# A change to a kernel

A Trainium2 kernel in raw Bass. Each change is traced through the code before it is run; then its result is given, and at the end why.

## The inputs

The reference program's inputs, by name, type and shape:

~~~text
L0_attn_x: float32 [4, 2048, 512]
L0_attn_log_tau: float32 [64]
L0_attn_log_dt: float32 []
L0_attn_mix: float32 [512, 64]
L0_attn_D: float32 [512]
L0_attn_norm1_w: float32 [512]
L0_attn_norm1_b: float32 [512]
L0_attn_norm2_w: float32 [512]
L0_attn_norm2_b: float32 [512]
L0_attn_fc1_w: float32 [2048, 512]
L0_attn_fc1_b: float32 [2048]
L0_attn_fc2_w: float32 [512, 2048]
L0_attn_fc2_b: float32 [512]
L0_ffn_w_freq_real: float32 [512, 512]
L0_ffn_w_freq_imag: float32 [512, 512]
L0_ffn_bias: float32 [512]
~~~

## The kernel

This version passes the check below. Parts that the changes do not touch are left out, as marked.

~~~python
from contextlib import ExitStack
import numpy as np
import concourse.bass as bass
from concourse import mybir
ALU = mybir.AluOpType
ACT = mybir.ActivationFunctionType
F32 = mybir.dt.float32
F16 = mybir.dt.float16
I32 = mybir.dt.int32
BF16 = mybir.dt.bfloat16
AX_X = mybir.AxisListType.X
AX_XY = mybir.AxisListType.XY
RMAX = bass.bass_isa.ReduceOp.max
P = 128
BATCH, TIME, C, HID, NST = 4, 2048, 512, 2048, 64
KC = C // P
HC = HID // P
TILES = BATCH * TIME // P
PER_BATCH = TIME // P
GT = 4
GROUPS = TILES // GT
PAIRS = GROUPS // 2
# ... lines 23 to 25 left out
QUADS = GROUPS // 4
# ... lines 27 to 33 left out
REG = 8192
def broadcast_rows(ap, n, parts=P):
    return bass.AP(tensor=ap.tensor, offset=0, ap=[[0, parts], [1, n]])
def build(nc, x, wr, wi, ffn_bias, fc1t, fc2t, fc1b, fc2b, n1w, n1b, n2w, n2b, dskip, mixt, log_tau, log_dt,
# ... lines 38 to 42 left out
    w1_dram = nc.dram_tensor("w1_scratch", (P, 2 * KC * HID), F16, kind="Internal").ap()
    b1n_dram = nc.dram_tensor("b1n_scratch", (1, HID), F32, kind="Internal").ap()
    with ExitStack() as ctx:
        def sb(name, shape, dt):
            return ctx.enter_context(nc.sbuf_tensor(name, shape, dt))
        def sem(name):
            return ctx.enter_context(nc.semaphore(name))
# ... lines 50 to 53 left out
        m_parts = sb("m_parts", [P, 2, KC, C], F16)
# ... lines 55 to 68 left out
        va = sb("va", [P, 10, GT], F32)
# ... lines 70 to 72 left out
        peak_k = sb("peak_k", [P, KC], F32)
        n2ws = sb("n2ws", [P, KC], F32)
        sc = sb("sc", [P, 20 + HC], F32)
        bounds = sb("bounds", [P, 8], F32)
        ubias = sb("ubias", [P, GT], F32)
        b1n = sb("b1n", [P, HC], F32)
        b1p = sb("b1p", [P, HC], F32)
        colsb = sb("colsb", [P, HC + 2 * KC], F32)
        psum = ctx.enter_context(nc.psum_tensor("psum", [P, 8, 512], F32))
        xbuf = [area(i * GT * C, GT * C).rearrange("p (j c) -> p j c", j=GT) for i in range(4)]
        taps_flat = taps[:, :, :, :, :].rearrange("p r t s c -> p (r t s c)")
        one_block = P * 2 * OC
        zt = taps_flat[:, one_block:2 * one_block].rearrange("p (r s k t) -> p r s k t", r=2, s=2, k=KC)
        bias_parts = taps_flat[:, 0:C].bitcast(BF16)
        bias_rows = taps_flat[:, C:C + P].bitcast(BF16)
        bias_rest = taps_flat[:, 2 * C:4 * C].bitcast(F32)
        uring = taps_flat[:, 2 * one_block:4 * one_block].bitcast(F32).rearrange("p (r c) -> p r c", r=GT)
        u_pairs = area(REG, 4 * REG).rearrange("p (b c t) -> p b c t", b=BLOCKS, c=BLK)
        u_flat = area(REG, 4 * REG).bitcast(F16).rearrange("p (n s) -> p s n", s=2)
        pairs = [state_parts[:, :, :].rearrange("p i c -> p (i c)"), taps_flat[:, 2 * C:4 * C]]
# ... lines 93 to 97 left out
        wr_sb, wi_sb, at_re, at_im, m_full = [table(KC, C) for _ in range(5)]
        cos_sb, sin_sb = table(KC, HALF), table(KC, HALF)
# ... lines 100 to 103 left out
        wfull1 = area(3 * REG, REG).rearrange("p (k h) -> p k h", k=KC)
        wsplit = area(4 * REG, REG).bitcast(F16)
        wsplit_k = wsplit.rearrange("p (s k h) -> p s k h", s=2, k=KC)
# ... lines 107 to 120 left out
        w2_full = area(0, REG).rearrange("p (h n) -> p h n", h=HC)
        w2_peak_cols = sc[:, 20:20 + HC]
        w1_sb = area(0, REG).bitcast(F16).rearrange("p (s k h) -> p s k h", s=2, k=KC)
        w2_sb = area(REG, REG).bitcast(F16).rearrange("p (s h n) -> p s h n", s=2, h=HC)
        hid = area(2 * REG, REG).bitcast(F16).rearrange("p (s h t) -> p s h t", s=2, h=HC)
        def buffer(at):
            return area(at, GT * C).rearrange("p (j c) -> p j c", j=GT)
        at3, at4, size = 3 * REG, 4 * REG, GT * C
        rbuf = [buffer(at4), buffer(at3)]
        x2buf = [buffer(at3 + size), buffer(at3 + 2 * size)]
        ybuf = buffer(at4 + size)
        first_y, first_x1 = buffer(2 * REG), buffer(2 * REG + size)
        gt = area(at4 + 2 * size, size).bitcast(F16).rearrange("p (s k t) -> p s k t", s=2, k=KC)
        h32 = area(at4 + 3 * size, size).rearrange("p (r t) -> p r t", r=4)
# ... lines 135 to 140 stand in the diff
            return sc[:, i:i + 1]
        M_BANKS = (0, 4, 6, 0)
        S_U, S_K, S_W1, S_W2, S_H, S_M = range(6)
        C_Y, C_W1, C_2, C_M, C_MIX = range(8, 13)
        C_B = 13
        smalls_loaded = sem("smalls_loaded")
        table_loaded = [sem(f"{n}_loaded") for n in ("wr", "cos", "wi", "sin")]
        fc1_loaded = sem("fc1_loaded")
        w2_raw = [sem(f"w2_raw{i}") for i in range(8)]
        w2_high, w2_low = sem("w2_high"), sem("w2_low")
# ... lines 151 to 158 left out
        bounds_ready, gate, sp_gate = sem("bounds_ready"), sem("gate"), sem("sp_gate")
# ... lines 160 to 174 left out
        first_loaded = [sem(f"first_loaded{j}") for j in range(GT)]
        state_psum, state_scanned, state_mixed = sem("state_psum"), sem("state_scanned"), sem("state_mixed")
        state_high, state_low, state_zero = sem("state_high"), sem("state_low"), sem("state_zero")
        y_psum, y_staged = sem("y_psum"), sem("y_staged")
        y_stored = [[sem(f"y_stored{b}_{i}") for i in range(8 if b < 2 else 1)] for b in range(BLOCKS)]
        w1_loaded, fc2b_loaded = sem("w1_loaded"), sem("fc2b_loaded")
        yg_loaded = sem("yg_loaded")
        r_loaded = [sem("r_loaded0"), sem("r_loaded1")]
        out_stored = [sem("out_stored0"), sem("out_stored1")]
        xm_sum, xm_bn, xm_aggr, xm_var, xm_rstd, xm_coef = [sem(n) for n in
# ... lines 185 to 196 stand in the diff
            step(1, 0, 1)
            with eng.Fori(1, PAIRS - 1) as pair:
                step(2 * pair, pair, 0)
                step(2 * pair + 1, pair, 1)
            step(GROUPS - 2, PAIRS - 1, 0)
            step(GROUPS - 1, PAIRS - 1, 1)
        def low_half(j):
            return pairs[j % 2].rearrange("p (c s) -> p s c", s=2)[:, 0, :]
        def high_half(j):
            return pairs[j % 2].rearrange("p (c s) -> p s c", s=2)[:, 1, :]
        def is_first(g):
            return isinstance(g, int) and g == 0
        def in_drain(n):
            return isinstance(n, int) and n >= DRAIN
        def is_last(g):
            return isinstance(g, int) and g == GROUPS - 1
        def rows(dram, g):
            return dram[bass.ds(g * (GT * P), GT * P), :].rearrange("(j p) c -> p j c", j=GT)
        def each_tile(eng, slot):
# ... lines 216 to 224 left out
            for g in range(GROUPS - 4, GROUPS + LAG):
                step(g, g // 4, g % 4)
        X_RSTD, X_SHIFT = (1, 8), (2, 9)
        DRAIN = TILES - 7
        class Tile:
            def __init__(self, g, quad, q, j, d):
# ... lines 231 to 235 left out
                self.real = not isinstance(g, int) or 0 <= self.g < GROUPS
        def at_least(eng, semaphore, value):
            if not (isinstance(value, int) and value <= 0):
# ... lines 239 to 245 left out
        A_STEPS = ("exp ln e_taps e_out e_in e_tile at0 at1 at2 at3 high0 high1 m0 high2 m1 high3 m2 m3 "
                   "bias").split()
# ... lines 248 to 252 left out
        def _(sp):
# ... lines 254 to 261 left out
            sp.dma_start(colsb[:, 0:HC], fc1b).then_inc(smalls_loaded, 16)
            sp.dma_start(colsb[:, HC:HC + KC], n2w).then_inc(smalls_loaded, 16)
            sp.dma_start(colsb[:, HC + KC:HC + 2 * KC], n2b).then_inc(smalls_loaded, 16)
# ... lines 265 to 278 left out
            sp.wait_ge(prep_a, A["bias"])
# ... lines 280 to 290 left out
            def load(g, quad, q):
                sp.wait_ge(u_norm, 4 * g)
                sp.sem_inc(sp_gate, 1)
# ... lines 294 to 306 left out
            store(GROUPS - 4, QUADS - 1, 0)
            load(GROUPS - 4, QUADS - 1, 0)
            for q in range(1, 4):
                store(GROUPS - 4 + q, QUADS - 1, q)
# ... lines 311 to 357 left out
            sp.wait_ge(y_stored[2][0], 16 * 8)
            for j in range(GT):
                sp.dma_start(first_x1[:, j, :], x1_dram[j * P:(j + 1) * P, :]).then_inc(first_loaded[j], 16)
                sp.dma_start(first_y[:, j, 0:C - BLK], y_dram[j, :, 0:C - BLK]).then_inc(first_loaded[j], 16)
            load_w1(7)
            sp.wait_ge(y_staged, OBLOCKS)
            for i in range(8):
                store_y(BLOCKS - 1, i)
            def load_y(g):
                sp.dma_start(ybuf, y_dram[bass.ds(g * GT, GT), :, :].rearrange("j p c -> p j c"))\
# ... lines 368 to 385 stand in the diff
                sp.dma_start(out[at:at + P, :], x2buf[1][:, j, :]).then_inc(out_stored[1], 16)
            sp.wait_ge(out_stored[0], 16 * PAIRS)
            sp.wait_ge(out_stored[1], 16 * (PAIRS + GT - 1))
        @block.gpsimd
        def _(pool):
            pool.memset(peak[:, :], 0.0).then_inc(pool_set, 1)
            pool.memset(taps_zero, 0.0).then_inc(pool_set, 1)
            pool.memset(mhalf[:, :], -0.5).then_inc(pool_set, 1)
            pool.memset(onehot, 0.0).then_inc(pool_set, 1)
# ... lines 395 to 412 left out
            def x_power(g, q):
                pool.wait_ge(x_var, g + 1)
                at_least(pool, z_ready, 4 * (g - 1))
                power(va[:, X_RSTD[q % 2], :], va[:, 0, :], x_rstd)
# ... lines 417 to 425 left out
            def slot(g, quad, q, j):
                def weigh():
                    t = Tile(g, quad, q, j, -7)
                    if is_last(t.g):
# ... lines 430 to 432 left out
                    elif t.real and not in_drain(t.n):
# ... lines 434 to 438 left out
                draining = isinstance(g, int) and g >= GROUPS
# ... lines 440 to 442 left out
                if j == 0 and before.real:
                    pool.wait_ge(x1_var, before.g + 1)
                    power(va[:, 4, :], va[:, 3, :], x1_rstd)
                if j == 0 and after.real and not is_first(after.g):
                    x_power(after.g, after.q)
                if j == 1 and before.real:
                    pool.wait_ge(v_var, before.g + 1)
                    power(va[:, 6, :], va[:, 5, :], v_rstd)
# ... lines 451 to 479 left out
            def residual(g, par):
                pool.wait_ge(xm_var, g + 1)
                power(va[:, 1, :], va[:, 0, :], xm_rstd)
                for j in range(GT):
                    pool.wait_ge(r_sum, 4 * g + j + 1)
                    pool.tensor_tensor(rbuf[par][:, j, :], rbuf[par][:, j, :], fc2_bias, ALU.add)\
# ... lines 486 to 488 left out
            def step(g, pair, par):
                if not is_first(g):
                    for j in range(GT):
                        pool.wait_ge(z3_ready, 4 * (g - 1) + j + 1)
                        pool.tensor_tensor(x2buf[1 - par][:, j, :], x2buf[1 - par][:, j, :], half_bias[:, :],
                                           ALU.add).then_inc(x2b_ready, 1)
                if not is_last(g):
                    pool.wait_ge(z2_ready, 4 * g + 4)
                    residual(g + 1, 1 - par)
                pool.wait_ge(x2_var, g + 1)
                power(va[:, 4, :], va[:, 3, :], x2_rstd)
            each_group(pool, step)
            for j in range(GT):
                pool.wait_ge(z3_ready, 4 * (GROUPS - 1) + j + 1)
                pool.tensor_tensor(x2buf[1][:, j, :], x2buf[1][:, j, :], half_bias[:, :], ALU.add)\
                    .then_inc(x2b_ready, 1)
        @block.scalar
        def _(act):
# ... lines 507 to 509 left out
            act.activation(tmp_b, tmp_b, ACT.Ln, bias=1.0).then_inc(prep_a, 1)
            act.wait_ge(prep_v, V["dt"])
            act.wait_ge(pool_set, 9)
            act.activation(e_taps, steps, ACT.Exp, scale=neg_a[:, 64:65]).then_inc(prep_a, 1)
            act.activation(e_out, steps, ACT.Exp, scale=neg_a[:, 64:65], bias=neg_a[:, 64:65]).then_inc(prep_a, 1)
            act.activation(e_in, neg_a[:, 0:64], ACT.Exp, scale=left).then_inc(prep_a, 1)
            act.activation(e_tile, neg_a[:, 64:65], ACT.Exp, scale=float(P)).then_inc(prep_a, 1)
            for oc in range(KC):
# ... lines 518 to 521 left out
                act.activation(first_sb[:, 2 * (oc % 2), :], bank(b)[:, 0:HALF], ACT.Copy)
                act.activation(first_sb[:, 2 * (oc % 2) + 1, :], bank(b + 2)[:, 0:HALF], ACT.Copy)\
                   .then_inc(prep_a, 1)
            def m_even(i):
# ... lines 526 to 528 left out
                act.activation(even_sb[:, i % 2, :], bank(M_BANKS[i])[:, 0:HALF], ACT.Copy).then_inc(prep_a, 1)
            def w1_high(k):
                act.activation(wsplit_k[:, 0, k, :], wfull1[:, k, :], ACT.Copy, scale=n2ws[:, k:k + 1])\
# ... lines 532 to 541 left out
            def pair_up(t):
                if isinstance(t.n, int) and t.n == 0:
# ... lines 544 to 546 left out
                act.activation(u_pairs[:, :, :, bass.ds(t.n, 1)],
                               pairs[t.j % 2].bitcast(F32).rearrange("p (b c o) -> p b c o", b=BLOCKS, o=1),
                               ACT.Copy).then_inc(u_paired, 1)
            def slot(g, quad, q, j):
                t = Tile(g, quad, q, j, 1)
                if t.real:
                    act.wait_ge(zt_psum, t.n + 1)
                    at_least(act, ffn_psum, t.n - 1)
                    act.activation(zt[:, t.j % 2, 0, :, :].rearrange("p k t -> p (k t)"), bank(t.j % 2), ACT.Copy)\
                       .then_inc(zt_high, 1)
                t = Tile(g, quad, q, j, 2)
                if t.real:
                    act.wait_ge(x_coef, t.g + 1)
                    at_least(act, zt_psum, t.n - 3)
                    act.activation(ring[:, t.j, :], xbuf[t.q][:, t.j, :], ACT.Identity,
                                   scale=va[:, X_RSTD[t.q % 2], t.j:t.j + 1],
                                   bias=va[:, X_SHIFT[t.q % 2], t.j:t.j + 1]).then_inc(z_ready, 1)
# ... lines 564 to 567 left out
                if t.real:
# ... lines 569 to 573 left out
                    act.activation(high_half(t.j), uring[:, t.j, :], ACT.Copy).then_inc(u_high, 1)
                t = Tile(g, quad, q, j, -6)
                if t.real:
                    act.wait_ge(u_coef, t.g + 1)
                    at_least(act, u_low, t.n - 3)
                    act.activation(uring[:, t.j, :], xbuf[t.q][:, t.j, :], ACT.Identity,
                                   scale=va[:, 7, t.j:t.j + 1], bias=ubias[:, t.j:t.j + 1]).then_inc(u_norm, 1)
                if isinstance(g, int) and (g, j) == (1, 0):
                    act.wait_ge(prep_pe, E["bias3"])
                    act.activation(b1n_row.rearrange("o (b n) -> o b n", b=4), psum[0:1, 4:8, :], ACT.Copy)\
                       .then_inc(prep_a, 1)
            each_tile(act, slot)
            pair_up(Tile(GROUPS - 1, QUADS - 1, 3, GT - 1, 0))
            def state_part(o, i):
# ... lines 588 to 591 left out
                act.activation(dst, src, ACT.Copy).then_inc(state_high, 1)
            def stage_y(blk, o, i):
                act.wait_ge(y_psum, o + 1)
                stage = area(blk * REG, REG).rearrange("p (t c) -> p c t", c=BLK)
                act.activation(stage[:, bass.ds((o - blk * (BLK // OC)) * OC, OC), :],
                               bank(4 + i).rearrange("p (c t) -> p c t", c=OC), ACT.Copy, scale=scale(C_Y))\
                   .then_inc(y_staged, 1)
            def w2_high_part(h):
                act.activation(w2_sb[:, 0, bass.ds(h, 1), :], w2_full[:, bass.ds(h, 1), :], ACT.Copy,
                               scale=scale(S_W2)).then_inc(w2_high, 1)
# ... lines 602 to 615 left out
            quad_of_eights(0, 0, False)
            for blk, a, b in ((0, 1, 4), (1, 4, 8), (2, 8, SPLIT)):
                with act.Fori(a, b) as q:
                    quad_of_eights(blk, q, False)
            for q in range(SPLIT, SPLIT + 4):
                quad_of_eights(q // 4, q, True)
            with act.Fori(SPLIT + 4, OBLOCKS // 4 - 1) as q:
                quad_of_eights(3, q, False)
            quad_of_eights(3, OBLOCKS // 4 - 1, False, last=True)
            def z2(g, j):
# ... lines 626 to 650 stand in the diff
                    if not (is_first(g) and hc < 4):
                        act.wait_ge(h_low, HC * g + hc - 3)
                    act.activation(h32[:, hc % 4, :],
                                   bank(hc % 2), ACT.Gelu, scale=scale(C_W1), bias=b1p[:, hc:hc + 1])\
# ... lines 655 to 672 stand in the diff
            def done(ins, name):
                count[0] += 1
                assert V[name] == count[0], name
                ins.then_inc(prep_v, 1)
                return ins
            def own(name):
                dve.wait_ge(prep_v, V[name])
            dve.wait_ge(smalls_loaded, 16 * N_SMALLS)
            done(dve.scalar_tensor_tensor(out=tmp_a, in0=logs, scalar=-1.0, in1=logs, op0=ALU.mult, op1=ALU.min),
                 "nx")
# ... lines 683 to 692 left out
            done(dve.scalar_tensor_tensor(out=from_state[0:NST, 1, :], in0=e_out[0:NST, :], scalar=big,
                                          in1=from_state[0:NST, 0, :], op0=ALU.mult, op1=ALU.subtract), "q_low")
# ... lines 695 to 698 left out
            for half in range(2):
                ins = dve.scalar_tensor_tensor(out=to_state[:, 1, half * NST:(half + 1) * NST], in0=e_in,
                                               scalar=big, in1=to_state[:, 0, half * NST:(half + 1) * NST],
                                               op0=ALU.mult, op1=ALU.subtract)
# ... lines 703 to 726 left out
            dve.tensor_scalar(scale(S_U), bounds[:, 4:5], 2.0 ** 14, None, ALU.mult)
            dve.tensor_scalar(scale(S_K), bounds[:, 5:6], 2.0 ** 14, None, ALU.mult)
            dve.tensor_scalar(scale(C_MIX), bounds[:, 5:6], 2.0 ** -16, None, ALU.mult)
            done(dve.tensor_scalar(scale(C_Y), bounds[:, 0:1], bounds[:, 1:2], 2.0 ** -28, ALU.mult, ALU.mult),
# ... lines 731 to 733 left out
            dve.tensor_scalar(w1s[:, :], w1s[:, :], scale(S_U), None, ALU.mult)
            done(dve.tensor_scalar(b1s[:, :], b1s[:, :], scale(S_U), None, ALU.mult), "vecs")
# ... lines 736 to 741 left out
            done(dve.scalar_tensor_tensor(out=k_out[:, :, 1, :], in0=k_psum, scalar=k_scale,
                                          in1=k_out[:, :, 0, :], op0=ALU.mult, op1=ALU.subtract), "k_low")
            done(dve.tensor_scalar(mix_s[:, :], mix_s[:, :], scale(C_MIX), None, ALU.mult), "mixw")
            def aggregate(chain, bn_done, aggr_done, g):
                dve.wait_ge(bn_done, g + 1)
                dve.sem_inc(gate, 1)
# ... lines 748 to 760 left out
            def x_variance(g):
                at_least(dve, x_rstd, g)
                variance(0, x_aggr, x_var, va[:, 0, :], g)
            def x_shift(g, q):
                dve.wait_ge(x_rstd, g + 1)
                dve.scalar_tensor_tensor(out=va[:, X_SHIFT[q % 2], :], in0=mv[:, 0, :, 0], scalar=-1.0,
                                         in1=va[:, X_RSTD[q % 2], :], op0=ALU.mult, op1=ALU.mult).then_inc(x_coef, 1)
            def a_transposed(oc):
                dve.wait_ge(prep_a, A[f"at{oc}"])
                b = 4 * (oc % 2)
                for dst, first, psum_term, sign in ((at_re, first_sb[:, 2 * (oc % 2), :], bank(b + 1), 1),
                                                    (at_im, first_sb[:, 2 * (oc % 2) + 1, :], bank(b + 3), -1)):
                    rest = dst[:, oc, C - 1:HALF - 1:-1]
                    if sign > 0:
                        dve.tensor_tensor(dst[:, oc, 0:HALF], first, psum_term[:, 0:HALF], ALU.add)
                        dve.tensor_tensor(rest, first[:, 1:HALF - 1], psum_term[:, 1:HALF - 1], ALU.subtract)
                    else:
                        dve.tensor_tensor(dst[:, oc, 0:HALF], first, psum_term[:, 0:HALF], ALU.subtract)
                        ins = dve.scalar_tensor_tensor(out=rest, in0=psum_term[:, 1:HALF - 1], scalar=-1.0,
                                                       in1=first[:, 1:HALF - 1], op0=ALU.mult, op1=ALU.subtract)
# ... lines 781 to 793 left out
            done(dve.tensor_tensor(peak_k[:, :], peak_k[:, :], colsb[:, HC:HC + KC], ALU.mult), "pkw")
# ... lines 795 to 799 left out
            dve.tensor_scalar(scale(C_W1), bounds[:, 0:1], 2.0 ** -14, None, ALU.mult)
            done(dve.tensor_scalar(n2ws[:, :], colsb[:, HC:HC + KC], bounds[:, 4:5], 2.0 ** 14, ALU.mult, ALU.mult),
# ... lines 802 to 805 left out
            def m_whole(i):
                dve.wait_ge(prep_a, A[f"m{i}"])
                odd = bank(M_BANKS[i] + 1)
                dve.tensor_tensor(m_full[:, i, 0:HALF], even_sb[:, i % 2, :], odd[:, 0:HALF], ALU.add)
                dve.tensor_tensor(m_full[:, i, C - 1:HALF - 1:-1], even_sb[:, i % 2, 1:HALF - 1],
                                  odd[:, 1:HALF - 1], ALU.subtract).then_inc(m_written, 1)
                dve.wait_ge(m_written, i + 1)
                done(peak_of(5 + i, m_full[:, i, :]), f"m{i}")
            def w1_low(k):
                dve.wait_ge(prep_a, A[f"high{k}"])
                done(dve.scalar_tensor_tensor(out=wsplit_k[:, 1, k, :], in0=wfull1[:, k, :],
                                              scalar=n2ws[:, k:k + 1], in1=wsplit_k[:, 0, k, :],
                                              op0=ALU.mult, op1=ALU.subtract), f"low{k}")
# ... lines 819 to 830 left out
            dve.tensor_scalar(scale(S_M), bounds[:, 4:5], 2.0 ** 14, None, ALU.mult)
            dve.tensor_scalar(scale(C_B), bounds[:, 4:5], 2.0 ** 14 * 2 * C, None, ALU.mult)
            done(dve.tensor_scalar(scale(C_M), bounds[:, 0:1], 2.0 ** -14 * 0.5 / C, None, ALU.mult), "scales2")
# ... lines 834 to 836 left out
            done(dve.tensor_scalar(m_flat[:, 0, :], m_src, scale(S_M), None, ALU.mult), "mhigh")
            own("mhigh")
            done(dve.scalar_tensor_tensor(out=m_flat[:, 1, :], in0=m_src, scalar=scale(S_M), in1=m_flat[:, 0, :],
                                          op0=ALU.mult, op1=ALU.subtract), "mlow")
            def v_variance(g, meanwhile):
                dve.wait_ge(x1_rstd, g + 1)
                dve.tensor_tensor(va[:, 5, :], mv[:, 1, :, 1], va[:, 4, :], ALU.mult).then_inc(v_var0, 1)
                at = bass.ds(4 * g, GT)
                dve.tensor_copy(alpha1[:, at], va[:, 4, :])
                dve.wait_ge(v_var0, 3 * g + 1)
                dve.tensor_tensor(va[:, 5, :], va[:, 5, :], va[:, 4, :], ALU.mult).then_inc(v_var0, 1)
                dve.scalar_tensor_tensor(out=beta1[:, at], in0=mv[:, 1, :, 0], scalar=-1.0, in1=va[:, 4, :],
# ... lines 849 to 851 left out
                dve.tensor_scalar(va[:, 5, :], va[:, 5, :], EPS, None, ALU.add).then_inc(v_var, 1)
            def u_coefs(g):
# ... lines 854 to 856 left out
                dve.tensor_tensor(va[:, 7, :], va[:, 4, :], va[:, 6, :], ALU.mult)
                dve.tensor_tensor(ubias[:, :], beta1[:, bass.ds(4 * g, GT)], va[:, 6, :], ALU.mult)\
                   .then_inc(u_coef, 1)
            def zt_low_part(t):
                if t.real:
                    dve.wait_ge(zt_high, t.n + 1)
                    dve.tensor_tensor(zt[:, t.j % 2, 1, :, :].rearrange("p k t -> p (k t)"), bank(t.j % 2),
                                      zt[:, t.j % 2, 0, :, :].rearrange("p k t -> p (k t)"), ALU.subtract)\
                       .then_inc(zt_low, 1)
            def u_low_part(t):
                if t.real:
                    dve.wait_ge(u_high, t.n + 1)
                    dve.tensor_tensor(low_half(t.j), uring[:, t.j, :], high_half(t.j), ALU.subtract)\
                       .then_inc(u_low, 1)
            def drained(t):
                if t.real and in_drain(t.n):
                    if is_last(t.g):
# ... lines 874 to 881 left out
            def split_bias():
                dve.tensor_scalar(bias_rest, half_bias[:, :], scale(C_B), None, ALU.mult).then_inc(bias_parted, 1)
                steps_done = 1
                for at, n in ((slice(0, P), 1), (slice(32, 64), 1), (slice(64, P), 2)):
                    for _ in range(n):
                        if at.start:
                            dve.wait_ge(bias_parted, steps_done)
                            dve.tensor_tensor(bias_rest[at, :], bias_rest[at, :], bias_parts[at, :], ALU.subtract)\
# ... lines 890 to 895 left out
            def slot(g, quad, q, j):
                before, after, later = [Tile(g, quad, q, j, d) for d in (-GT, GT, 2 * GT)]
                t = Tile(g, quad, q, j, -1)
                if t.real:
                    dve.wait_ge(ffn_psum, t.n + 1)
                    dve.scalar_tensor_tensor(out=xbuf[t.q][:, t.j, :], in0=bank(2 + t.j % 2), scalar=scale(C_M),
# ... lines 902 to 904 left out
                if isinstance(g, int) and (g, j) == (-1, 3):
# ... lines 906 to 912 left out
                if j == 0:
                    following = after.real and not is_first(after.g)
# ... lines 915 to 920 left out
                    if before.real:
                        variance(1, x1_aggr, x1_var, va[:, 3, :], before.g)
# ... lines 923 to 926 left out
                elif j == 1:
                    if after.real and not is_first(after.g):
# ... lines 929 to 941 left out
                if is_first(g) and j == 1:
# ... lines 943 to 947 left out
            def scan(o, i):
                dve.wait_ge(state_psum, o + 1)
                at_least(dve, state_low, o - 3)
                dve.tensor_tensor_scan(ring[:, i, :], carry[:, :], bank(i), 0.0, ALU.mult, ALU.add)\
                   .then_inc(state_scanned, 1)
            def low_part(o, i):
# ... lines 954 to 956 left out
                dve.tensor_tensor(dst, src, dst, ALU.subtract).then_inc(state_low, 1)
# ... lines 958 to 962 left out
            def w2_all_peaks():
                dve.wait_ge(w2_peaks, HC + 1)
                peak_of(9, w2_peak_cols)
                done(peak_of(10, b1p[:, :]), "peaks3")
            def w2_scales():
# ... lines 968 to 973 left out
                dve.tensor_scalar(scale(S_W2), bounds[:, 4:5], 2.0 ** 14, None, ALU.mult)
                dve.tensor_scalar(scale(S_H), bounds[:, 5:6], 2.0 ** 14, None, ALU.mult)
                done(dve.tensor_scalar(scale(C_2), bounds[:, 0:1], bounds[:, 1:2], 2.0 ** -28, ALU.mult,
                                       ALU.mult), "scales3")
                own("scales3")
            def w2_low_part(h):
                dve.wait_ge(w2_high, h + 1)
                dve.scalar_tensor_tensor(out=w2_sb[:, 1, bass.ds(h, 1), :], in0=w2_full[:, bass.ds(h, 1), :],
                                         scalar=scale(S_W2), in1=w2_sb[:, 0, bass.ds(h, 1), :],
                                         op0=ALU.mult, op1=ALU.subtract).then_inc(w2_low, 1)
            def quad_of_eights(q, first=False):
                for i in range(4):
# ... lines 986 to 988 left out
                    if isinstance(q, int) and PEAKS <= q < PEAKS + 4 and 4 * (q - PEAKS) + i >= 2:
# ... lines 990 to 994 left out
            dve.tensor_tensor(b1p[:, :], b1n[:, :], colsb[:, 0:HC], ALU.add).then_inc(w2_peaks, 1)
            for q in range(PEAKS, PEAKS + 4):
                quad_of_eights(q)
            for i in range(4):
                scan(4 * SPLIT + i, i)
                low_part(4 * SPLIT + i - 2, (i - 2) % 4)
                if i == 0:
                    w2_peak(HC - 2)
                    w2_peak(HC - 1)
# ... lines 1004 to 1017 left out
            def mixed(g, j, pair, par):
                y = first_y if is_first(g) else ybuf
                if is_first(g):
# ... lines 1021 to 1024 left out
                else:
                    if j == 0:
                        dve.wait_ge(yg_loaded, 16 * g)
                        dve.wait_ge(r_loaded[par], 16 * pair + 16 * par)
                    dve.scalar_tensor_tensor(out=y[:, j, :], in0=rbuf[par][:, j, :],
# ... lines 1030 to 1033 left out
                if j == GT - 1:
                    ins.then_inc(xm_bn, 1)
                    aggregate(0, xm_bn, xm_aggr, g)
                    variance(0, xm_aggr, xm_var, va[:, 0, :], g)
            def mixed_shift(g):
                dve.wait_ge(xm_rstd, g + 1)
                if not is_first(g):
                    dve.wait_ge(z2_ready, 4 * g)
                dve.scalar_tensor_tensor(out=va[:, 2, :], in0=mv[:, 0, :, 0], scalar=-1.0, in1=va[:, 1, :],
                                         op0=ALU.mult, op1=ALU.mult).then_inc(xm_coef, 1)
            def residual(g, j, par):
                y, x1 = (first_y, first_x1) if is_first(g) else (ybuf, rbuf[par])
# ... lines 1046 to 1060 stand in the diff
                                         op0=ALU.mult, op1=ALU.mult).then_inc(x2_coef, 1)
            def x3(g, j, par):
                dve.wait_ge(ffn2_psum, 4 * g + j + 1)
                dve.wait_ge(x2b_ready, 4 * g + j + 1)
                dve.scalar_tensor_tensor(out=x2buf[par][:, j, :], in0=bank(6 + j % 2), scalar=scale(C_M),
                                         in1=x2buf[par][:, j, :], op0=ALU.mult, op1=ALU.add)\
                   .then_inc(x3_ready, 1)
            for j in range(GT):
                dve.wait_ge(first_loaded[j], 32)
                dve.scalar_tensor_tensor(out=first_y[:, j, 0:C - BLK], in0=first_x1[:, j, 0:C - BLK],
                                         scalar=alpha1[:, j:j + 1], in1=first_y[:, j, 0:C - BLK],
                                         op0=ALU.mult, op1=ALU.add).then_inc(first_mixed, 1)
            dve.wait_ge(y_staged, OBLOCKS)
            dve.wait_ge(first_mixed, GT)
            for j in range(GT):
                mixed(0, j, 0, 0)
            mixed_shift(0)
# ... lines 1078 to 1084 stand in the diff
                for hc in range(HC):
                    dve.wait_ge(h_ready, HC * g + hc + 1)
                    dve.tensor_scalar(hid[:, 0, hc, :], h32[:, hc % 4, :], scale(S_H), None, ALU.mult)\
                       .then_inc(h_high, 1)
                    dve.wait_ge(h_high, HC * g + hc + 1)
# ... lines 1090 to 1097 stand in the diff
                        if hc == 6:
# ... lines 1099 to 1108 stand in the diff
                for j in range(GT):
                    dve.wait_ge(fc2_psum, 4 * g + j + 1)
                    dve.wait_ge(r_ready, 4 * g + j + 1)
                    dve.scalar_tensor_tensor(out=x2buf[par][:, j, :], in0=bank(4 + j % 2), scalar=scale(C_2),
                                             in1=rbuf[par][:, j, :], op0=ALU.mult, op1=ALU.add)\
                       .then_inc(x2_ready, 1)
                    dve.wait_ge(x2_ready, 4 * g + j + 1)
                    ins = dve.bn_stats(bn[:, 1, j, :], x2buf[par][:, j, :])
                ins.then_inc(x2_bn, 1)
                aggregate(1, x2_bn, x2_aggr, g)
# ... lines 1119 to 1129 stand in the diff
                if oc == 1:
                    pe.wait_ge(smalls_loaded, 16 * N_SMALLS)
                    pe.wait_ge(prep_a, A["e_taps"])
                    pe.wait_ge(pool_set, 12)
                    mix_c = mix_s[0:NST, :].rearrange("p (o c) -> p c o", c=OC)
                    drow_c = drow.rearrange("p (o c) -> p c o", c=OC)
                    for half in range(2):
                        at = slice(half * (P // 2), (half + 1) * (P // 2))
                        taps_psum = psum[0:OBLOCKS, 6 + half, :].rearrange("p (j c) -> p c j", c=OC)
                        for c in range(OC):
# ... lines 1140 to 1147 left out
                for i, (w, f) in enumerate(((wr_sb, cos_sb), (wi_sb, sin_sb), (wr_sb, sin_sb), (wi_sb, cos_sb))):
# ... lines 1149 to 1153 left out
                    for k in range(KC):
                        last = pe.matmul(bank(4 * (oc % 2) + i)[:, 0:HALF], w[:, k, oc * P:(oc + 1) * P],
                                         f[:, k, :], start=(k == 0), stop=(k == KC - 1))
# ... lines 1157 to 1159 left out
            for i in range(KC):
                if i == 3:
                    pe.wait_ge(prep_v, V["m0"])
                for odd, (a, f) in enumerate(((at_re, cos_sb), (at_im, sin_sb))):
                    for k in range(KC):
                        last = pe.matmul(bank(M_BANKS[i] + odd)[:, 0:HALF], a[:, k, i * P:(i + 1) * P],
                                         f[:, k, :], start=(k == 0), stop=(k == KC - 1))
                last.then_inc(prep_pe, 1)
            def bias(n):
                for k in range(KC):
                    last = pe.matmul(bank(4 + n)[0:1, :], colsb[:, HC + KC + k:HC + KC + k + 1],
                                     wfull1[:, k, n * C:(n + 1) * C], start=(k == 0), stop=(k == KC - 1))
                last.then_inc(prep_pe, 1)
            pe.wait_ge(prep_v, V["m1"])
            bias(0)
            bias(1)
            PASSES = ((0, 0), (0, 1), (1, 0))
            def transposes(dst, src, done):
                for k in range(KC):
                    last = pe.transpose(dst[:, k * P:(k + 1) * P], src[:, k * P:(k + 1) * P], ident[:, :])
                last.then_inc(done, 1)
            def ffn(dst, act_parts, done, bias=False, wait_for_bias=False):
                n = 0
                for k in range(KC):
                    for a, b in PASSES:
                        last = pe.matmul(dst, act_parts[:, a, k, :], m_parts[:, b, k, :], start=(n == 0),
                                         stop=(n == 3 * KC - 1 and not bias))
                        n += 1
                if bias:
# ... lines 1189 to 1194 left out
            def slot(g, quad, q, j):
                t = Tile(g, quad, q, j, 1)
                if t.real:
                    pe.wait_ge(z_ready, t.n + 1)
                    at_least(pe, zt_low, t.n - 1)
                    transposes(bank(t.j % 2), ring[:, t.j, :], zt_psum)
                t = Tile(g, quad, q, j, 0)
                if isinstance(t.n, int) and t.n == 0:
                    pe.wait_ge(prep_v, V["mlow"])
                if t.real:
# ... lines 1205 to 1207 left out
                    ffn(bank(2 + t.j % 2), zt[:, t.j % 2, :, :, :], ffn_psum, bias=True,
                        wait_for_bias=isinstance(t.n, int) and t.n == 0)
                if isinstance(g, int) and g == 0 and j in (0, 1):
                    bias(2 + j)
# ... lines 1212 to 1215 left out
            def states(o, i):
                at_least(pe, state_scanned, o - 3)
                for n, (a, b) in enumerate(PASSES):
                    last = pe.matmul(bank(i), to_state[:, a, :], u_part(o, b, 0, OC * TILES),
                                     start=(n == 0), stop=(n == 2))
                last.then_inc(state_psum, 1)
            def inside(o, i):
                at_least(pe, y_staged, o - 3)
                for c in range(OC):
                    for n, (a, b) in enumerate(PASSES):
                        pe.matmul(bank(4 + i)[:, c * TILES:(c + 1) * TILES], taps[:, i, :, a, c],
                                  u_part(o, b, c, TILES), start=(c == 0 and n == 0), stop=False,
                                  skip_group_check=True)
            def between(o, i):
                pe.wait_ge(state_high, o + 1)
                pe.wait_ge(state_low, o + 1)
                for part in range(2):
                    last = pe.matmul(bank(4 + i), from_state[:, part, :], state_parts[:, i % 2, :], start=False,
                                     stop=(part == 1), skip_group_check=True)
                last.then_inc(y_psum, 1)
            pe.wait_ge(u_paired, TILES)
            for o in range(3):
                states(o, o)
            pe.wait_ge(state_zero, 1)
            for o in range(OBLOCKS):
                if o + 3 < OBLOCKS:
                    states(o + 3, (o + 3) % 4)
                if o in (0, 2):
                    pe.wait_ge(taps_zeroed, 1 + o // 2)
# ... lines 1245 to 1284 stand in the diff
                    n = 0
                    for k in range(KC):
                        for a, b in PASSES:
                            last = pe.matmul(bank(hc % 2), w1_sb[:, a, k, hc * P:(hc + 1) * P], gt[:, b, k, :],
# ... lines 1289 to 1300 stand in the diff
                for j in range(GT):
                    if not (is_first(g) and j < 2):
                        pe.wait_ge(x2_ready, 4 * g + j - 1)
                    n = 0
                    for hc in range(HC):
                        if j == 0:
                            pe.wait_ge(h_low, HC * g + hc + 1)
                        for a, b in PASSES:
                            last = pe.matmul(bank(4 + j % 2), hid[:, a, hc, j * P:(j + 1) * P],
                                             w2_sb[:, b, hc, :], start=(n == 0), stop=(n == 3 * HC - 1))
                            n += 1
# ... lines 1312 to 1321 stand in the diff
    def get(name):
        return np.asarray(inputs["L0_" + name])
    def by_partition(v, n):
        return np.ascontiguousarray(v.reshape(n, P).T)
    turn = np.outer(np.arange(C), np.arange(C)) % C * (2 * np.pi / C)
    arrays = {
        "x": get("attn_x").reshape(TILES * P, C),
        "wr": get("ffn_w_freq_real"), "wi": get("ffn_w_freq_imag"), "ffn_bias": get("ffn_bias"),
        "fc1t": get("attn_fc1_w").T, "fc2t": get("attn_fc2_w").T,
        "fc1b": by_partition(get("attn_fc1_b"), HC), "fc2b": get("attn_fc2_b"),
        "n1w": get("attn_norm1_w"), "n1b": get("attn_norm1_b"),
        "n2w": by_partition(get("attn_norm2_w"), KC), "n2b": by_partition(get("attn_norm2_b"), KC),
# ... lines 1334 to 1346 left out
~~~

## The check

Each version is built for the chip and then run in the instruction-level simulator with its race detector on. The run must end, and the outputs must be finite and agree with the reference within bounds. A version can fail by a data race, a semaphore race, a deadlock, NaN or inf, wrong values, a read of memory that it has not written, or a refusal by the build. The simulator fills memory that was never written with NaN and refuses most reads of bytes that still belong to an earlier tile.

## Change 1, to the kernel above

~~~diff
--- before.py
+++ after.py
@@ -135,6 +135,8 @@
         z3t = area(at3 + 3 * size, size).bitcast(F16).rearrange("p (j s k t) -> p j s k t", j=GT, s=2, k=KC)
         fc2_bias = b1s[:, :]
         z3 = ring
+        z2_parts = taps_flat[:, 0:GT * 2 * C].rearrange("p (j s c) -> p j s c", j=GT, s=2)
+        z3_parts = taps_flat[:, GT * 2 * C:2 * GT * 2 * C].rearrange("p (j s c) -> p j s c", j=GT, s=2)
         def bank(i):
             return psum[:, i, :]
         def scale(i):
@@ -185,12 +187,14 @@
                                                             ("xm_sum", "xm_bn", "xm_aggr", "xm_var", "xm_rstd",
                                                              "xm_coef")]
         r_sum, r_ready, z2_ready = sem("r_sum"), sem("r_ready"), sem("z2_ready")
-        gt_psum, gt_high, gt_low = sem("gt_psum"), sem("gt_high"), sem("gt_low")
+        z2_high, z2_low = sem("z2_high"), sem("z2_low")
+        gt_turned = [sem(f"gt_turned{j}") for j in range(GT)]
         fc1_psum, h_ready, h_high, h_low = sem("fc1_psum"), sem("h_ready"), sem("h_high"), sem("h_low")
         fc2_psum, x2_ready = sem("fc2_psum"), sem("x2_ready")
         x2_bn, x2_aggr, x2_var, x2_rstd, x2_coef = [sem(n) for n in
                                                     ("x2_bn", "x2_aggr", "x2_var", "x2_rstd", "x2_coef")]
-        z3_ready, z3t_psum, z3t_high, z3t_low = [sem(n) for n in ("z3_ready", "z3t_psum", "z3t_high", "z3t_low")]
+        z3_ready, z3_high, z3_low = [sem(n) for n in ("z3_ready", "z3_high", "z3_low")]
+        z3t_turned = [sem(f"z3t_turned{j}") for j in range(GT)]
         x2b_ready, ffn2_psum, x3_ready = sem("x2b_ready"), sem("ffn2_psum"), sem("x3_ready")
         def each_group(eng, step):
             step(0, 0, 0)
@@ -368,18 +372,43 @@
                   .then_inc(yg_loaded, 16)
             def load_r(g, par):
                 sp.dma_start(rbuf[par], rows(x1_dram, g)).then_inc(r_loaded[par], 16)
+            def turn_z2(g, j):
+                sp.wait_ge(z2_low, 4 * g + j + 1)
+                sp.sem_inc(sp_gate, 1)
+                sp.dma_start_transpose(gt[:, :, :, j * P:(j + 1) * P].rearrange("p s k t -> p (s k) t"),
+                                       z2_parts[:, j, :, :].rearrange("p s c -> p (s c)")).then_inc(gt_turned[j], 16)
+            def turn_z3(g, j):
+                sp.wait_ge(z3_low, 4 * g + j + 1)
+                sp.sem_inc(sp_gate, 1)
+                if not is_first(g):
+                    sp.wait_ge(ffn2_psum, 4 * (g - 1) + j + 1)
+                sp.sem_inc(sp_gate, 1)
+                sp.dma_start_transpose(z3t[:, j, :, :, :].rearrange("p s k t -> p (s k) t"),
+                                       z3_parts[:, j, :, :].rearrange("p s c -> p (s c)")).then_inc(z3t_turned[j], 16)
+            for j in range(GT):
+                turn_z2(0, j)
             sp.wait_ge(y_stored[BLOCKS - 1][0], 16 * 8)
             def step(g, pair, par):
                 if not is_last(g):
-                    sp.wait_ge(gt_psum, 4 * g + 4)
+                    sp.wait_ge(z2_low, 4 * g + 4)
                     load_y(g + 1)
                     if not is_first(g):
                         sp.wait_ge(x2_ready, 4 * g)
                     load_r(g + 1, 1 - par)
                 if not is_first(g):
+                    for j in range(GT):
+                        turn_z3(g - 1, j)
+                if not is_last(g):
+                    sp.wait_ge(fc1_psum, HC * g + HC)
+                    sp.sem_inc(sp_gate, 1)
+                    for j in range(GT):
+                        turn_z2(g + 1, j)
+                if not is_first(g):
                     sp.wait_ge(x3_ready, 4 * g)
                     sp.dma_start(rows(out, g - 1), x2buf[1 - par]).then_inc(out_stored[1 - par], 16)
             each_group(sp, step)
+            for j in range(GT):
+                turn_z3(GROUPS - 1, j)
             for j in range(GT):
                 sp.wait_ge(x3_ready, TILES - GT + j + 1)
                 at = (TILES - GT + j) * P
@@ -626,25 +655,25 @@
                 act.wait_ge(xm_coef, g + 1)
                 act.wait_ge(r_sum, 4 * g + j + 1)
                 y = first_y if is_first(g) else ybuf
+                if not is_first(g):
+                    act.wait_ge(gt_turned[j], 16 * g)
+                act.activation(z2_parts[:, j, 0, :], y[:, j, :], ACT.Identity,
+                               scale=va[:, 1, j:j + 1], bias=va[:, 2, j:j + 1]).then_inc(z2_high, 1)
+                act.wait_ge(z2_high, 4 * g + j + 1)
                 act.activation(y[:, j, :], y[:, j, :], ACT.Identity,
                                scale=va[:, 1, j:j + 1], bias=va[:, 2, j:j + 1]).then_inc(z2_ready, 1)
-            def g_high(g, j):
-                act.wait_ge(gt_psum, 4 * g + j + 1)
-                act.activation(gt[:, 0, :, j * P:(j + 1) * P], bank(2 + j % 2).rearrange("p (k t) -> p k t", k=KC),
-                               ACT.Copy).then_inc(gt_high, 1)
             def z3_norm(g, par, j):
                 if j == 0:
                     act.wait_ge(x2_coef, g + 1)
+                if not is_first(g):
+                    act.wait_ge(z3t_turned[j], 16 * g)
+                    act.wait_ge(z3_low, 4 * (g - 1) + j + 1)
+                act.activation(z3_parts[:, j, 0, :], x2buf[par][:, j, :], ACT.Identity,
+                               scale=va[:, 4, j:j + 1], bias=va[:, 5, j:j + 1]).then_inc(z3_high, 1)
                 act.activation(z3[:, j, :], x2buf[par][:, j, :], ACT.Identity,
                                scale=va[:, 4, j:j + 1], bias=va[:, 5, j:j + 1]).then_inc(z3_ready, 1)
-            def z3_high(g, j):
-                act.wait_ge(z3t_psum, 4 * g + j + 1)
-                act.activation(z3t[:, j, 0, :, :].rearrange("p k t -> p (k t)"), bank(2 + j % 2), ACT.Copy)\
-                   .then_inc(z3t_high, 1)
             for j in range(GT):
                 z2(0, j)
-            for j in range(GT):
-                g_high(0, j)
             def step(g, pair, par):
                 for hc in range(HC):
                     act.wait_ge(fc1_psum, HC * g + hc + 1)
@@ -655,18 +684,11 @@
                        .then_inc(h_ready, 1)
                     if hc < GT and not is_first(g):
                         z3_norm(g - 1, 1 - par, hc)
-                    if hc in (3, 5, 7, 9) and not is_first(g):
-                        z3_high(g - 1, (hc - 3) // 2)
                     if 10 <= hc < 14 and not is_last(g):
                         z2(g + 1, hc - 10)
-                if not is_last(g):
-                    for j in range(GT):
-                        g_high(g + 1, j)
             each_group(act, step)
             for j in range(GT):
                 z3_norm(GROUPS - 1, 1, j)
-            for j in range(GT):
-                z3_high(GROUPS - 1, j)
         @block.vector
         def _(dve):
             count = [0]
@@ -1046,15 +1068,17 @@
                 dve.scalar_tensor_tensor(out=rbuf[par][:, j, :], in0=y[:, j, :],
                                          scalar=beta1[:, bass.ds(4 * g + j, 1)], in1=x1[:, j, :],
                                          op0=ALU.add, op1=ALU.add).then_inc(r_sum, 1)
-            def g_low(g, j):
-                dve.wait_ge(gt_high, 4 * g + j + 1)
-                dve.tensor_tensor(gt[:, 1, :, j * P:(j + 1) * P], bank(2 + j % 2).rearrange("p (k t) -> p k t", k=KC),
-                                  gt[:, 0, :, j * P:(j + 1) * P], ALU.subtract).then_inc(gt_low, 1)
-            def z3_low(g, j):
-                dve.wait_ge(z3t_high, 4 * g + j + 1)
-                dve.tensor_tensor(z3t[:, j, 1, :, :].rearrange("p k t -> p (k t)"), bank(2 + j % 2),
-                                  z3t[:, j, 0, :, :].rearrange("p k t -> p (k t)"), ALU.subtract)\
-                   .then_inc(z3t_low, 1)
+            def z2_split(g, j):
+                y = first_y if is_first(g) else ybuf
+                dve.wait_ge(z2_high, 4 * g + j + 1)
+                dve.wait_ge(z2_ready, 4 * g + j + 1)
+                dve.tensor_tensor(z2_parts[:, j, 1, :], y[:, j, :], z2_parts[:, j, 0, :], ALU.subtract)\
+                   .then_inc(z2_low, 1)
+            def z3_split(g, j):
+                dve.wait_ge(z3_high, 4 * g + j + 1)
+                dve.wait_ge(z3_ready, 4 * g + j + 1)
+                dve.tensor_tensor(z3_parts[:, j, 1, :], z3[:, j, :], z3_parts[:, j, 0, :], ALU.subtract)\
+                   .then_inc(z3_low, 1)
             def x2_shift(g):
                 dve.wait_ge(x2_rstd, g + 1)
                 dve.scalar_tensor_tensor(out=va[:, 5, :], in0=mv[:, 1, :, 0], scalar=-1.0, in1=va[:, 4, :],
@@ -1078,7 +1102,7 @@
             for j in range(GT):
                 residual(0, j, 0)
             for j in range(GT):
-                g_low(0, j)
+                z2_split(0, j)
             def step(g, pair, par):
                 if not is_first(g):
                     x2_shift(g - 1)
@@ -1090,8 +1114,8 @@
                     dve.scalar_tensor_tensor(out=hid[:, 1, hc, :], in0=h32[:, hc % 4, :], scalar=scale(S_H),
                                              in1=hid[:, 0, hc, :], op0=ALU.mult, op1=ALU.subtract)\
                        .then_inc(h_low, 1)
-                    if hc in (3, 5, 7, 9) and not is_first(g):
-                        z3_low(g - 1, (hc - 3) // 2)
+                    if 1 <= hc < 5 and not is_first(g):
+                        z3_split(g - 1, hc - 1)
                     if not is_last(g):
                         if 1 <= hc < 5:
                             mixed(g + 1, hc - 1, pair + par, 1 - par)
@@ -1099,10 +1123,11 @@
                             mixed_shift(g + 1)
                         if 6 <= hc < 10:
                             residual(g + 1, hc - 6, 1 - par)
-                for j in range(GT):
-                    if not is_last(g):
-                        g_low(g + 1, j)
-                    if not is_first(g):
+                        if hc >= 11:
+                            for j in ((hc - 11,) if hc < HC - 1 else ()):
+                                z2_split(g + 1, j)
+                if not is_first(g):
+                    for j in range(GT):
                         x3(g - 1, j, 1 - par)
                 if not (isinstance(g, int) and g < 2):
                     dve.wait_ge(out_stored[par], 16 * pair)
@@ -1119,11 +1144,10 @@
                 variance(1, x2_aggr, x2_var, va[:, 3, :], g)
             each_group(dve, step)
             x2_shift(GROUPS - 1)
-            for j in range(GT + 2):
-                if j < GT:
-                    z3_low(GROUPS - 1, j)
-                if j >= 2:
-                    x3(GROUPS - 1, j - 2, 1)
+            for j in range(GT):
+                z3_split(GROUPS - 1, j)
+            for j in range(GT):
+                x3(GROUPS - 1, j, 1)
         @block.tensor
         def _(pe):
             for oc in range(KC):
@@ -1245,40 +1269,15 @@
                 pe.wait_ge(taps_loaded[o % 4], 32 * (o // 4) + 32)
                 inside(o, o % 4)
                 between(o, o % 4)
-            def turn_z2(g, j):
-                pe.wait_ge(z2_ready, 4 * g + j + 1)
-                if is_first(g):
-                    if j >= 2:
-                        pe.wait_ge(gt_low, 4 * g + j - 1)
-                elif j < 2:
-                    if isinstance(g, int) and g == 1:
-                        pe.wait_ge(gt_low, j + 3)
-                    else:
-                        pe.wait_ge(z3t_low, 4 * (g - 2) + j + 3)
-                else:
-                    pe.wait_ge(gt_low, 4 * g + j - 1)
-                transposes(bank(2 + j % 2), (first_y if is_first(g) else ybuf)[:, j, :], gt_psum)
-            def turn_z3(g, j):
-                pe.wait_ge(z3_ready, 4 * g + j + 1)
-                if j < 2 and is_last(g):
-                    pe.wait_ge(z3t_low, 4 * (g - 1) + j + 3)
-                elif j < 2:
-                    pe.wait_ge(gt_low, 4 * g + j + 7)
-                else:
-                    pe.wait_ge(z3t_low, 4 * g + j - 1)
-                transposes(bank(2 + j % 2), z3[:, j, :], z3t_psum)
             def second_ffn(g, j):
-                pe.wait_ge(z3t_high, 4 * g + j + 1)
-                pe.wait_ge(z3t_low, 4 * g + j + 1)
+                pe.wait_ge(z3t_turned[j], 16 * (g + 1))
                 if not (is_first(g) and j < 2):
                     pe.wait_ge(x3_ready, 4 * g + j - 1)
                 ffn(bank(6 + j % 2), z3t[:, j, :, :, :], ffn2_psum)
-            for j in range(GT):
-                turn_z2(0, j)
             pe.wait_ge(w1_loaded, 16 * 8)
             def step(g, pair, par):
-                pe.wait_ge(gt_high, 4 * g + 4)
-                pe.wait_ge(gt_low, 4 * g + 4)
+                for j in range(GT):
+                    pe.wait_ge(gt_turned[j], 16 * (g + 1))
                 for hc in range(HC):
                     if not (is_first(g) and hc < 2):
                         pe.wait_ge(h_ready, HC * g + hc - 1)
@@ -1289,12 +1288,8 @@
                                              start=(n == 0), stop=(n == 3 * KC - 1))
                             n += 1
                     last.then_inc(fc1_psum, 1)
-                    if hc in (3, 5, 7, 9) and not is_first(g):
-                        turn_z3(g - 1, (hc - 3) // 2)
-                for j in range(GT):
-                    if not is_last(g):
-                        turn_z2(g + 1, j)
-                    if not is_first(g):
+                if not is_first(g):
+                    for j in range(GT):
                         second_ffn(g - 1, j)
                 if is_first(g):
                     pe.wait_ge(w2_low, HC)
@@ -1312,10 +1307,7 @@
                     last.then_inc(fc2_psum, 1)
             each_group(pe, step)
             for j in range(GT):
-                turn_z3(GROUPS - 1, j)
-                if j >= 1:
-                    second_ffn(GROUPS - 1, j - 1)
-            second_ffn(GROUPS - 1, GT - 1)
+                second_ffn(GROUPS - 1, j)
 def kernel(**inputs):
     import concourse.bacc as bacc
     from concourse.bass_utils import run_bass_kernel_spmd
~~~

### Trace

1. The hunks in order.
   - `z2_parts`, `z3_parts`: new f16 views of `taps_flat`.
   - Semaphores: the `gt_*` and `z3t_*` psum/high/low sets go. `z2_high/low`, `z3_high/low`, `gt_turned[4]` and `z3t_turned[4]` come.
   - SP: new `turn_z2`, `turn_z3` (`dma_start_transpose` into `gt`, `z3t`). `load_y` now waits on `z2_low`.
   - ACT: `z2` and `z3_norm` also write the f16 high part. `g_high` and `z3_high` are removed.
   - DVE: `z2_split`, `z3_split` replace `g_low`, `z3_low`. They sit at hc 11..14 and 1..4, and `x3` gets a loop of its own.
   - PE: the transposes through banks 2 and 3 go. It waits on `gt_turned[j]` and `z3t_turned[j]`.

2. Do the views fit? TILES = 64, and `bank(4+i)` viewed as `(c t)` with `c=OC` holds 512 columns, so OC = 8. Then `one_block` = 128·2·8 = 2048, and four ring slots give 8192 f16. `z2_parts` takes 0:4096 and `z3_parts` takes 4096:8192. They are disjoint and end exactly at the edge.

3. Is `taps` dead when `z2(0,0)` writes? ACT waits `xm_coef` ≥ 1 and `r_sum`, which DVE gives only after `dve.wait_ge(y_staged, OBLOCKS)`. Each `stage_y` waits `y_psum` ≥ o+1, raised by the last matmul of `between(o)`, after `inside(o)`. So the last PE read of `taps` precedes the write. `pairs[1]` and `uring` belong to the first phase, which ended before `u_paired` reached 64. The left-out aliases cannot be followed.

4. Destinations. `gt` is 2·4·512 = 4096 f16, one `size` of 2048 words at `at4 + 2*size`. That region was block 3 of `u_pairs`, finished with by the same y chain. The block 3 stage lies at 3·REG, so issuing `turn_z2(0,j)` before the `y_stored[3]` wait does not touch it. `z3t` at `at3+3*size` does overlap that stage, but its first write is in SP `step(1)`, after `sp.wait_ge(y_stored[BLOCKS - 1][0], 16 * 8)`.

5. Are the transposes legal and the same in meaning? The source is [128, 1024] f16 in SBUF and the output is [128, 8, 128] in SBUF. The Trainium skill's DMA page asks for HWDGE, a 2-byte dtype, an SBUF destination, a partition count that is a multiple of 16, and 32-byte alignment. SP issues it, and the j offset is 256 bytes in `gt` and 2048 bytes in `z3t`. `s` and `k` merge, since the s stride is 4·512 elements for `gt` and 4·128 for `z3t`. Source column (s,k,c) goes to block (s k), partition c, as the old PE transposes did. High is still the f16 of the same fp32 and low is the difference.

6. Could two transposing streams overlap? The same page warns of silent corruption between streams from different queues. Every printed transpose DMA is on `sp`, and no other queue visibly has one.

7. Semaphore counts. `turn_z2(g,j)` needs `z2_low` 4g+j+1, hence `z2(g,j)`, which waits `gt_turned[j]` ≥ 16g: all earlier turns of that j are complete. For g=0 there is none; g=1 asks 16; g=15 asks 240. `z3t_turned[j]` works likewise through `z3_norm`. So no two DMAs share one semaphore in flight. PE asks 16(g+1), the full count.

8. WAR on `gt`: SP waits `fc1_psum` ≥ 16g+16 before `turn_z2(g+1,j)`, so every fc1 matmul of g has read it. WAR on `z3t`: `turn_z3(g,j)` waits `ffn2_psum` ≥ 4(g-1)+j+1, the reader of the previous group. WAR on `z2_parts`: ACT waits `gt_turned`. DVE's low write waits `z2_high`, which comes after that. For the high part as a DMA source, SP's `z2_low` follows DVE's wait on `z2_high`.

9. `y` is rewritten in place after the high activation reads it, with `act.wait_ge(z2_high, 4*g+j+1)` between. `z2_split` waits `z2_ready`. `load_y(g+1)` now waits `z2_low` 4g+4, and the last reader of `ybuf` is `z2_split(g,3)`. PE no longer reads it, so the lost `gt_psum` wait leaves no gap. `first_y` lies under `hid`, but DVE reads it in `z2_split(0,j)` before its `hid` writes, whose `h_ready` already depends on all four turns.

10. `z3` in `ring`: `z3_norm(g)` waits `z3_low` 4(g-1)+j+1, so the only reader, `z3_split`, is done. Pool changes `x2buf` after `z3_ready`. Does the high activation's read precede that? It is the earlier instruction on ACT, whose queue the skill's PSUM page calls strict FIFO, and `z3_ready` is raised by the later one. The scale columns `va[:,1]` and `va[:,4]` are overwritten by Pool only after `z2_ready` and `z3_ready`, also after the high reads.

11. Deadlock, step 0. SP's four early turns need `z2_low` 1..4. DVE gives these after `residual(0)` from loads SP already issued. SP then waits the block 3 stores, loads y and r of group 1, and waits `fc1_psum` 16. DVE's `mixed(1)` needs those loads, which come first. ACT `z2(1,0)` runs at hc 10, DVE's split at hc 11 after `h_ready` 12, and ACT gives h 11 after `z2(1,0)`. The last, j=3, pairs ACT hc 13 with DVE hc 14. The inner loop is empty at hc 15, so four splits run per group.

12. A middle trip, g=2. SP waits `z2_low` 12 (DVE step 1), loads y of group 3, waits `x2_ready` 8, loads r of group 3, then turns z3 of group 1. `z3_split(1,0)` at hc 1 follows ACT's `z3_norm(1,0)` at hc 0, which needs `z3t_turned[0]` 16 from SP step 1. PE's fc1 does not wait on the z3 turns of group 1, so `fc1_psum` reaches 48. SP then turns z2(3), and `second_ffn(1,j)` finds `z3t_turned` 32. `x3(1,j)` raises `x3_ready` to 8 and SP stores group 1. DVE's wait for `out_stored[0]` ≥ 16 concerns group 0, stored in SP step 1.

13. The last trip, g=15: no `turn_z2`, `turn_z3(14)`, `x3_ready` 60. Afterwards `turn_z3(15,j)` needs `ffn2_psum` 57..60, which PE step 15 gives. PE then waits `z3t_turned` 256. From j=2, `second_ffn` waits `x3_ready` 61 and 62; DVE issues `x3` in j order. No cycle appears.

14. Of the removed PE waits, some guarded banks 2 and 3, which this phase no longer uses. The first fc1 write to banks 0/1 follows `gt_turned`, itself after the DVE scans. Banks 6/7 keep the `x3_ready` wait. `h32` and `hid` keep theirs.

15. No fault was found. The riskiest new access is the DMA write into `gt` while fc1 may still be reading, closed by `sp.wait_ge(fc1_psum, HC * g + HC)`. What is left is the builder's acceptance of the 3-D SBUF-to-SBUF transpose and the left-out aliases. The forecast is a pass.

Verdict before the run: it passes the check (chance of passing: 77 in 100).

### Result

The version passed the check. It also gave the right result on a Trainium2 chip.

## Why change 1 passed

A near version failed with a semaphore race:

~~~text
SemaphoreRace: PE (I-10240) waits for semaphore $238 z3t_turned >= 16, which can be met by SP (I-548) (incremented it to 16) and also by SP (I-560) (incremented it to 64): on hardware the wait may pass after either.
~~~

From that version to this one (the hunks that bear on the fault; 5 others are left out):

~~~diff
--- before.py
+++ after.py
@@ -375,5 +377,5 @@
                 sp.sem_inc(sp_gate, 1)
                 sp.dma_start_transpose(gt[:, :, :, j * P:(j + 1) * P].rearrange("p s k t -> p (s k) t"),
-                                       z2_parts[:, j, :, :].rearrange("p s c -> p (s c)")).then_inc(gt_turned, 16)
+                                       z2_parts[:, j, :, :].rearrange("p s c -> p (s c)")).then_inc(gt_turned[j], 16)
             def turn_z3(g, j):
                 sp.wait_ge(z3_low, 4 * g + j + 1)
@@ -383,5 +385,5 @@
                 sp.sem_inc(sp_gate, 1)
                 sp.dma_start_transpose(z3t[:, j, :, :, :].rearrange("p s k t -> p (s k) t"),
-                                       z3_parts[:, j, :, :].rearrange("p s c -> p (s c)")).then_inc(z3t_turned, 16)
+                                       z3_parts[:, j, :, :].rearrange("p s c -> p (s c)")).then_inc(z3t_turned[j], 16)
             for j in range(GT):
                 turn_z2(0, j)
~~~

The change moves the transposes of z2 and z3, now made after the split by ACT and DVE, from PE to DMA transposes issued by `sp`, four per group with nothing between them that waits for an earlier one to land. The place that could most easily break is how PE and ACT learn which of the four has landed. The Trainium skill's DMA page states that two DMAs in flight sharing one semaphore can satisfy a wait early, because the later one's increments fill the count, and it asks for one semaphore per in-flight slot.

This version keeps that rule: `gt_turned` and `z3t_turned` are lists of GT semaphores, and PE waits `pe.wait_ge(z3t_turned[j], 16 * (g + 1))`. The next turn of the same j is ordered behind the previous one: `z3_norm` waits `z3t_turned[j]` at 16 * g before it rewrites `z3_parts`, and `turn_z3` waits for the resulting `z3_low`.

The near version used a single `z3t_turned`, which every turn raised by 16. Its message says that PE's wait for 16 can be met by I-548, which took it to 16, and also by I-560, which took it to 64. These are likely the first and fourth turns of group 0. `gt_turned` had the same form; the message names only `z3t_turned`.

The trace in hindsight. The forecast was right. Step 7 decided it: one semaphore per j, with each turn complete before the next on that j, so "no two DMAs share one semaphore in flight". Recounted: 16 * g gives 16 at g=1 and 240 at g=15; PE's last wait is 256; `z2_parts` and `z3_parts` end at 4096 and 8192 f16.

Step 3 left the unseen aliases of `taps_flat` open, step 6 rested on the printed DMAs alone, and step 15 doubted that the builder accepts the 3-D SBUF-to-SBUF transpose. The build and the simulator pass settle the last, and the reported chip result shows that the transpose gives right values there. The aliases caused no failure in these runs.

To carry over. When several DMAs issued back to back report to later waits that each mean one particular DMA, check that each in-flight slot has its own semaphore, and that the next DMA on that semaphore is ordered after the wait for the previous one, or after the increments which that wait counts.
